# A change to a kernel

A Trainium2 kernel in Tile. Each change is traced through the code before it is run; then its result is given, and at the end why.

## The kernel

This version passes the check below. Lines that stand in the diff are not repeated here, as marked.

~~~python
# ... lines 1 to 24 stand in the diff
@with_exitstack
def tile_two_layers(ctx: ExitStack, tc: tile.TileContext, a: dict, out: bass.AP):
    nc = tc.nc
    x = a["x"]
    B, S, D = x.shape
    TE = a["cond_2048"].shape[1]
# ... lines 31 to 49 stand in the diff
    nc.gpsimd.memset(minus_half, -0.5)
    def load_x(b):
        xt = work.tile([P, NT, D], F32, name="xt", bufs=3)
# ... lines 53 to 156 stand in the diff
        add_h = const.tile([P, NC, B], F32, name=f"add_h{i}")
        for c in range(NC):
            e_ps = bank()
            for s in range(2):
# ... lines 161 to 174 stand in the diff
                add[:, c], scale, col(f"ln{i}y_b", c), shift, ALU.mult, ALU.add
            )
# ... lines 177 to 182 stand in the diff
            st = small.tile([P, 6], F32, name=f"st{i}", tag="st")
# ... lines 184 to 196 stand in the diff
        ps = bank()
        for c in range(NC):
            for t in range(NT):
                nc.tensor.transpose(ps[:, ds(c * S + t * P, P)], src[:, t, ts(c, P)], ident)
        return ps.rearrange("p (c n) -> p c n", c=NC)
    def layer_input(src, i):
# ... lines 203 to 463 stand in the diff
                next(s)
            except StopIteration:
                running.remove(s)
        turn += 1
_INS = [
    "x", "cond_2048", "mask_BxSx1_fk1", "mask_BxS_ff1",
    "L0_cond_ln_w", "L0_cond_ln_b", "L0_cond_Wq", "L0_cond_bq", "L0_cond_Wk", "L0_cond_bk",
    "L0_cond_Wv", "L0_cond_bv", "L0_cond_W_emb", "L0_cond_b_emb", "L0_cond_ln2_w", "L0_cond_ln2_b",
    "L0_cond_W_out", "L0_cond_b_out",
    "L1_cond_norm_w", "L1_cond_norm_b", "L1_cond_q_w", "L1_cond_q_b", "L1_cond_k_w", "L1_cond_k_b",
    "L1_cond_v_w", "L1_cond_v_b", "L1_cond_emb_w", "L1_cond_emb_b", "L1_cond_sb_norm_w",
    "L1_cond_sb_norm_b", "L1_cond_out_w", "L1_cond_out_b",
]
_OUTS = [((32, 256, 256), "float32")]
def kernel(**inputs):
    import numpy as _np
    import concourse.bacc as _bacc
    import concourse.tile as _tile
    from concourse import mybir as _mybir
    from concourse.bass_utils import run_bass_kernel_spmd as _run
    nc = _bacc.Bacc("TRN2", target_bir_lowering=False, num_devices=1)
    arrays, args = {}, {}
    for name in _INS:
        arr = _np.ascontiguousarray(inputs[name])
        arrays[f"in_{name}_dram"] = arr
        args[name] = nc.dram_tensor(
            f"in_{name}_dram", arr.shape, _mybir.dt.from_np(arr.dtype), kind="ExternalInput"
        ).ap()
    shape, dtype = _OUTS[0]
    out = nc.dram_tensor("out_0_dram", shape, _mybir.dt.from_np(_np.dtype(dtype)), kind="ExternalOutput").ap()
    with _tile.TileContext(nc) as tc:
        tile_two_layers(tc, args, out)
    r = _run(nc, [arrays], core_ids=[0])
    return r.results[0]["out_0_dram"]
~~~

## The check

Each version is built for the chip and then run in the instruction-level simulator with its race detector on. The run must end, and the outputs must be finite and agree with the reference within bounds. A version can fail by a data race, a semaphore race, a deadlock, NaN or inf, wrong values, a read of memory that it has not written, or a refusal by the build. The simulator fills memory that was never written with NaN and refuses most reads of bytes that still belong to an earlier tile. Tile gives a tile its slot at its first write; tiles of one tag take their slots in the order in which the code first writes them, while other ready work may be reordered; a deadlock over slots is found when the kernel is built. The race detector takes semaphore waits and drains, with what follows from them, as order. Queue order serves between TensorE's matmuls and transposes, except in the row-tile case below; on another engine it does not order a compute instruction's write after an earlier compute instruction's read, whatever the distance. It also counts as data races, when nothing orders them, two engines on one PSUM bank and 32-partition quadrant, reads included; two matmuls from different row tiles of one tiling mode into one bank and quadrant; and two Pool instructions in which different Q7 cores both read or both write the same 16 partitions, the cores being counted from each operand's start partition. A wait on an engine's compute instruction covers its earlier compute instructions. Most reads of SBUF or PSUM bytes last written under another tensor's name are refused, padding included.

## Change 1, to the kernel above

~~~diff
--- before.py
+++ after.py
@@ -1,24 +1,27 @@
 from contextlib import ExitStack
 import concourse.bass as bass
 import concourse.tile as tile
-from concourse import mybir
+from concourse import bass_isa, mybir
 from concourse.bass import ds, ts
-from concourse.masks import make_block_diagonal, make_identity
+from concourse.masks import make_identity
 from concourse._compat import with_exitstack
 F32 = mybir.dt.float32
+F32R = mybir.dt.float32r
 AF = mybir.ActivationFunctionType
 ALU = mybir.AluOpType
 AX = mybir.AxisListType
 P = 128
 EPS = 1e-5
 MASKED = -1000000.0
-LAG = 7
+LAG = 11
 _VECTORS = [
-    ("ln0_w", 2), ("ln0_b", 2), ("ln0y_w", 2), ("ln0y_b", 2), ("emb0_b", 4),
-    ("ln1_w", 2), ("ln1_b", 2), ("ln1y_w", 2), ("ln1y_b", 2), ("emb1_b", 4),
+    ("ln0_w", "L0_cond_ln_w", 2), ("ln0_b", "L0_cond_ln_b", 2),
+    ("ln0y_w", "L0_cond_ln2_w", 2), ("ln0y_b", "L0_cond_ln2_b", 2), ("emb0_b", "L0_cond_b_emb", 4),
+    ("ln1_w", "L1_cond_norm_w", 2), ("ln1_b", "L1_cond_norm_b", 2),
+    ("ln1y_w", "L1_cond_sb_norm_w", 2), ("ln1y_b", "L1_cond_sb_norm_b", 2), ("emb1_b", "L1_cond_emb_b", 4),
 ]
-_ROW, _at = {"q1_b": 0}, 4
-for _name, _rows in _VECTORS:
+_ROW, _at = {}, 0
+for _name, _, _rows in _VECTORS:
     _ROW[_name] = _at
     _at += _rows
 NROW = _at
@@ -31,19 +34,25 @@
     NT = S // P
     NC = D // P
     NK = TE // P
+    NTOK = B * S // P
+    H1 = 16
     NG = 4
-    NTOK = B * S // P
+    NSLOT = 8
+    MASK_ROWS = slice(3, P, 32)
+    MAX_ROWS = slice(7, P, 32)
     const = ctx.enter_context(tc.tile_pool(name="const", bufs=1))
     work = ctx.enter_context(tc.tile_pool(name="work", bufs=2))
     small = ctx.enter_context(tc.tile_pool(name="small", bufs=4))
+    dram = ctx.enter_context(tc.tile_pool(name="dram", bufs=1, space=bass.MemoryType.DRAM))
     psum = ctx.enter_context(tc.tile_pool(name="psum", bufs=8, space=bass.MemoryType.PSUM))
-    def bank():
-        return psum.tile([P, 512], F32, tag="bank", name="bank")
+    def bank(dtype=F32):
+        return psum.tile([P, 512], dtype, tag="bank", name="bank")
+    def f(ap):
+        return ap.bitcast(F32)
     ident = const.tile([P, P], F32, name="ident")
     make_identity(nc, ident)
-    blocks = const.tile([P, P], F32, name="blocks")
-    make_block_diagonal(nc, blocks, 32)
-    block_ones = blocks.rearrange("p (j l) -> p j l", l=32)[:, :, 0]
+    ident_r = const.tile([P, P], F32R, name="ident_r")
+    nc.vector.tensor_copy(ident_r, ident)
     ones = const.tile([1, P], F32, name="ones")
     nc.gpsimd.memset(ones, 1.0)
     minus_half = const.tile([P, NT], F32, name="minus_half")
@@ -53,104 +62,102 @@
         nc.sync.dma_start(xt, x[b].rearrange("(t p) d -> p t d", p=P))
         return xt
     x_first = load_x(0)
-    m_rows = const.tile([NTOK, 2, P], F32, name="m_rows")
-    nc.sync.dma_start(m_rows[:, 0, :], a["mask_BxSx1_fk1"].rearrange("b (t p) o -> (b t) (p o)", p=P))
-    nc.sync.dma_start(m_rows[:, 1, :], a["mask_BxS_ff1"].rearrange("b (t p) -> (b t) p", p=P))
     rows = const.tile([NROW, P], F32, name="rows")
-    nc.vector.memset(rows, 0.0)
-    nc.vector.memset(rows[0:4, :].rearrange("g (j l) -> g j l", l=32)[:, :, 17], 1.0)
-    nc.sync.dma_start(
-        rows[0:4, :].rearrange("g (j l) -> g j l", l=32)[:, :, 0:16],
-        a["L1_cond_q_b"].rearrange("(g j l) -> g j l", j=4, l=16),
-    )
-    for name, arg in (
-        ("ln0_w", "L0_cond_ln_w"), ("ln0_b", "L0_cond_ln_b"),
-        ("ln0y_w", "L0_cond_ln2_w"), ("ln0y_b", "L0_cond_ln2_b"), ("emb0_b", "L0_cond_b_emb"),
-        ("ln1_w", "L1_cond_norm_w"), ("ln1_b", "L1_cond_norm_b"),
-        ("ln1y_w", "L1_cond_sb_norm_w"), ("ln1y_b", "L1_cond_sb_norm_b"), ("emb1_b", "L1_cond_emb_b"),
-    ):
-        n = a[arg].shape[0] // P
+    for name, arg, n in _VECTORS:
         nc.sync.dma_start(rows[_ROW[name] : _ROW[name] + n, :], a[arg].rearrange("(r p) -> r p", p=P))
-    def load_w(dst, arg):
-        nc.sync.dma_start(dst, a[arg].rearrange("(k p) n -> p k n", p=P))
-    wqv0 = const.tile([P, NC, 2 * D], F32, name="wqv0")
-    load_w(wqv0[:, :, 0:D], "L0_cond_Wq")
-    load_w(wqv0[:, :, D : 2 * D], "L0_cond_Wv")
-    wk0 = const.tile([P, NC, D], F32, name="wk0")
-    load_w(wk0, "L0_cond_Wk")
-    bqv0 = const.tile([1, 2 * D], F32, name="bqv0")
-    nc.sync.dma_start(bqv0[:, 0:D], a["L0_cond_bq"].rearrange("(o n) -> o n", o=1))
-    nc.sync.dma_start(bqv0[:, D : 2 * D], a["L0_cond_bv"].rearrange("(o n) -> o n", o=1))
-    kb0 = const.tile([2, D], F32, name="kb0")
-    nc.vector.memset(kb0, 1.0)
-    nc.sync.dma_start(kb0[1:2, :], a["L0_cond_bk"].rearrange("(o n) -> o n", o=1))
-    cond = work.tile([B, TE], F32, name="cond", tag="p1")
-    nc.sync.dma_start(cond, a["cond_2048"])
-    wemb = [const.tile([P, NK, 2 * D], F32, name=f"wemb{i}") for i in range(2)]
-    load_w(wemb[0], "L0_cond_W_emb")
-    wout = [const.tile([P, NC, D], F32, name=f"wout{i}") for i in range(2)]
-    load_w(wout[0], "L0_cond_W_out")
-    bout = const.tile([P, 2, D], F32, name="bout")
-    for i, arg in enumerate(("L0_cond_b_out", "L1_cond_out_b")):
-        nc.sync.dma_start(bout[:, i, :], a[arg].partition_broadcast(P))
-    wqk1 = [work.tile([P, NC, D], F32, name=f"w{n}", tag="p0") for n in range(2)]
-    load_w(wqk1[0], "L1_cond_q_w")
-    load_w(wqk1[1], "L1_cond_k_w")
-    wv1 = const.tile([P, NC, D], F32, name="wv1")
-    load_w(wv1, "L1_cond_v_w")
-    bv1 = const.tile([1, D], F32, name="bv1")
-    nc.sync.dma_start(bv1, a["L1_cond_v_b"].rearrange("(o n) -> o n", o=1))
-    load_w(wemb[1], "L1_cond_emb_w")
-    load_w(wout[1], "L1_cond_out_w")
-    kb1 = const.tile([2, NG, 4, 32], F32, name="kb1")
-    nc.vector.memset(kb1, 0.0)
-    nc.vector.memset(kb1[:, :, :, 16], 1.0)
-    nc.vector.memset(kb1[0:1, :, :, 16], 0.0)
-    nc.vector.memset(kb1[0:1, :, :, 17], 1.0)
-    nc.sync.dma_start(
-        kb1[1:2, :, :, :].rearrange("o g j l -> o (g j) l")[:, :, 0:16],
-        a["L1_cond_k_b"].rearrange("(o h l) -> o h l", o=1, l=16),
-    )
-    for w in wout:
-        nc.gpsimd.tensor_scalar(w, w, 0.5, None, ALU.mult)
-    wqk1p = const.tile([P, NC, 2, NG * 4, 32], F32, name="wqk1p")
-    nc.gpsimd.memset(wqk1p, 0.0)
-    for n in range(2):
-        for k in range(NC):
-            nc.gpsimd.tensor_copy(
-                wqk1p[:, k, n, :, 0:16], wqk1[n][:, k].rearrange("p (h l) -> p h l", l=16)
-            )
     cols_ps = bank()
     nc.tensor.transpose(cols_ps[:, 0:NROW], rows, ident[:NROW, :NROW])
     cols = const.tile([P, NROW], F32, name="cols")
     nc.vector.tensor_copy(cols, cols_ps[:, 0:NROW])
     def col(name, i=0):
         return cols[:, _ROW[name] + i : _ROW[name] + i + 1]
+    turn_of = [0]
+    def spare(shape, name):
+        turn_of[0] += 1
+        return work.tile(shape, F32, name=name, tag=f"p{turn_of[0] % 4}")
+    def load_w(*args):
+        ws = []
+        for arg in args:
+            w = spare([P, NC, D], "w_raw")
+            nc.sync.dma_start(w, a[arg].rearrange("(k p) n -> p k n", p=P))
+            ws.append(w)
+        return ws
+    def parts(name, ws, engine):
+        n = D * len(ws)
+        hi = const.tile([P, NC, n], F32R, name=f"{name}_hi")
+        lo = const.tile([P, NC, n], F32R, name=f"{name}_lo")
+        for i, w in enumerate(ws):
+            engine.tensor_copy(hi[:, :, ts(i, D)], w)
+            engine.tensor_tensor(lo[:, :, ts(i, D)], w, f(hi[:, :, ts(i, D)]), ALU.subtract)
+        return hi, lo
+    def scaled(ws, name):
+        for w in ws:
+            for k in range(NC):
+                nc.vector.tensor_scalar(w[:, k], w[:, k], col(name, k), None, ALU.mult)
+    def lnb_rep(i):
+        rep = const.tile([P, NC, P], F32, name=f"lnb{i}")
+        for k in range(NC):
+            nc.vector.tensor_copy(rep[:, k], col(f"ln{i}_b", k).to_broadcast([P, P]))
+        return rep
+    def bias_rows(name, ws, rep, args):
+        n = D * len(args)
+        b_row = const.tile([1, n], F32, name=f"{name}_row")
+        for i, arg in enumerate(args):
+            nc.sync.dma_start(b_row[:, ts(i, D)], a[arg].rearrange("(o n) -> o n", o=1))
+        bc = const.tile([P, n], F32, name=name)
+        for i in range(len(args)):
+            ps = bank()
+            for k in range(NC):
+                nc.tensor.matmul(ps[:, 0:D], rep[:, k], ws[i][:, k], start=(k == 0), stop=False)
+            nc.tensor.matmul(ps[:, 0:D], ones, b_row[:, ts(i, D)], start=False, stop=True)
+            nc.vector.tensor_copy(bc[:, ts(i, D)], ps[:, 0:D])
+        return bc
+    rep0 = lnb_rep(0)
+    w_raw = load_w("L0_cond_Wq", "L0_cond_Wv", "L0_cond_Wk")
+    bqvk0 = bias_rows("bqvk0", w_raw, rep0, ("L0_cond_bq", "L0_cond_bv", "L0_cond_bk"))
+    scaled(w_raw, "ln0_w")
+    w0 = parts("w0", w_raw, nc.vector)
+    wout, bout = [], const.tile([P, 2, D], F32, name="bout")
+    def load_out(i, w_arg, b_arg):
+        w = load_w(w_arg)
+        nc.gpsimd.tensor_scalar(w[0], w[0], 0.5, 0.0, ALU.mult, ALU.add)
+        wout.append(parts(f"wout{i}", w, nc.vector))
+        nc.sync.dma_start(bout[:, i, :], a[b_arg].partition_broadcast(P))
+    m_rows = const.tile([NTOK, 2, P], F32, name="m_rows")
+    nc.sync.dma_start(m_rows[:, 0, :], a["mask_BxSx1_fk1"].rearrange("b (t p) o -> (b t) (p o)", p=P))
+    nc.sync.dma_start(m_rows[:, 1, :], a["mask_BxS_ff1"].rearrange("b (t p) -> (b t) p", p=P))
     mcol_ps = bank()
     for i in range(2):
         nc.tensor.transpose(mcol_ps[:, i * NTOK : (i + 1) * NTOK], m_rows[:, i, :], ident[:NTOK, :NTOK])
     mcol = const.tile([P, 2, NTOK], F32, name="mcol")
     nc.vector.tensor_copy(mcol.rearrange("p i n -> p (i n)"), mcol_ps[:, 0 : 2 * NTOK])
-    m_terms = const.tile([NTOK, 2, P], F32, name="m_terms")
-    nc.vector.tensor_scalar(m_terms, m_rows, -1.0, 1.0, ALU.mult, ALU.add)
+    tcol = const.tile([P, NTOK], F32, name="tcol")
+    nc.vector.tensor_scalar(tcol, mcol[:, 0], -1.0, 1.0, ALU.mult, ALU.add)
+    nc.vector.tensor_scalar(tcol, tcol, MASKED, None, ALU.mult)
+    m_terms = work.tile([NTOK, P], F32, name="m_terms", bufs=1)
+    nc.vector.tensor_scalar(m_terms, m_rows[:, 1], -1.0, 1.0, ALU.mult, ALU.add)
     nc.vector.tensor_scalar(m_terms, m_terms, MASKED, None, ALU.mult)
-    def load_terms(b):
-        terms = small.tile([2, NT, 2, P], F32, name="terms", bufs=3)
-        nc.gpsimd.memset(terms, 1.0)
-        for t in range(NT):
-            nc.sync.dma_start(terms[0:1, t], m_terms[b * NT + t : b * NT + t + 1])
-        return terms
-    cond_t = work.tile([B, TE], F32, name="cond_t", tag="p1")
+    t_parts = work.tile([NTOK, 2, P], F32R, name="t_parts", bufs=1)
+    nc.vector.tensor_copy(t_parts[:, 0], m_terms)
+    nc.vector.tensor_tensor(t_parts[:, 1], m_terms, f(t_parts[:, 0]), ALU.subtract)
+    t_dram = dram.tile([2, 2, NTOK, P], F32, name="t_dram")
+    for w in range(2):
+        nc.sync.dma_start(t_dram[w].rearrange("i n p -> n i p"), f(t_parts))
+    cond = spare([B, TE], "cond")
+    nc.sync.dma_start(cond, a["cond_2048"])
+    cond_t = spare([B, TE], "cond_t")
     nc.scalar.activation(cond_t, cond, AF.Tanh, scale=0.5)
-    cond_s = work.tile([B, TE], F32, name="cond_s", tag="p2")
-    nc.vector.scalar_tensor_tensor(cond_s, cond_t, 1.0, cond, ALU.add, ALU.mult)
-    nc.vector.tensor_scalar(cond_s, cond_s, 0.5, None, ALU.mult)
+    nc.vector.scalar_tensor_tensor(cond_t, cond_t, 1.0, cond, ALU.add, ALU.mult)
+    nc.vector.tensor_scalar(cond_t, cond_t, 0.5, None, ALU.mult)
     condT_ps = bank()
     for k in range(NK):
-        nc.tensor.transpose(condT_ps[:, k * B : (k + 1) * B], cond_s[:, ts(k, P)], ident[:B, :B])
+        nc.tensor.transpose(condT_ps[:, k * B : (k + 1) * B], cond_t[:, ts(k, P)], ident[:B, :B])
     condT = const.tile([P, NK, B], F32, name="condT")
     nc.vector.tensor_copy(condT.rearrange("p k b -> p (k b)"), condT_ps[:, 0 : NK * B])
-    def modulation(i):
+    def modulation(i, w_arg):
+        wemb = [spare([P, 2 * D], "wemb") for _ in range(NK)]
+        for k in range(NK):
+            nc.sync.dma_start(wemb[k], a[w_arg][ts(k, P), :])
         mul = const.tile([P, NC, B], F32, name=f"mul{i}")
         add = const.tile([P, NC, B], F32, name=f"add{i}")
         mul_h = const.tile([P, NC, B], F32, name=f"mul_h{i}")
@@ -161,14 +168,14 @@
                 for k in range(NK):
                     nc.tensor.matmul(
                         e_ps[:, s * B : (s + 1) * B],
-                        wemb[i][:, k, ts(s * NC + c, P)],
+                        wemb[k][:, ts(s * NC + c, P)],
                         condT[:, k, :],
                         start=(k == 0),
                         stop=(k == NK - 1),
                     )
-            scale = small.tile([P, B], F32, name="scale")
+            scale = small.tile([P, B], F32, name="scale", bufs=2)
             nc.vector.tensor_scalar(scale, e_ps[:, 0:B], col(f"emb{i}_b", c), 1.0, ALU.add, ALU.add)
-            shift = small.tile([P, B], F32, name="shift")
+            shift = small.tile([P, B], F32, name="shift", bufs=2)
             nc.vector.tensor_scalar(shift, e_ps[:, B : 2 * B], col(f"emb{i}_b", NC + c), None, ALU.add)
             nc.vector.tensor_scalar(mul[:, c], scale, col(f"ln{i}y_w", c), None, ALU.mult)
             nc.vector.scalar_tensor_tensor(
@@ -177,6 +184,38 @@
         nc.vector.tensor_scalar(mul_h, mul, 0.5, None, ALU.mult)
         nc.vector.tensor_scalar(add_h, add, 0.5, None, ALU.mult)
         return mul, add, mul_h, add_h
+    def by_row(ap):
+        return ap.rearrange("p (u w r) -> p w r u", w=2, r=16)
+    def layer1_weights():
+        w_raw = load_w("L1_cond_q_w", "L1_cond_k_w", "L1_cond_v_w")
+        for n in range(2):
+            w = spare([P, NC, D], "w_perm")
+            for k in range(NC):
+                for c in range(NC):
+                    nc.gpsimd.tensor_scalar(
+                        w[:, k, ts(c, P)].rearrange("p (w r u) -> p w r u", w=2, u=4), by_row(w_raw[n][:, k, ts(c, P)]),
+                        1.0, 0.0, ALU.mult, ALU.add,
+                    )
+            w_raw[n] = w
+        b_rows = const.tile([4, 2, P], F32, name="b_rows")
+        for n, arg in enumerate(("L1_cond_q_b", "L1_cond_k_b")):
+            nc.sync.dma_start(b_rows[2 * n : 2 * n + 2, 0], a[arg].rearrange("(c p) -> c p", p=P))
+        nc.vector.tensor_copy(
+            b_rows[:, 1].rearrange("p (w r u) -> p w r u", w=2, u=4), by_row(b_rows[:, 0])
+        )
+        qk_bias = const.tile([P, 4], F32, name="qk_bias")
+        b_ps = bank()
+        for n in range(4):
+            for k in range(NC):
+                nc.tensor.matmul(
+                    b_ps[:, n : n + 1], w_raw[n // NC][:, k, ts(n % NC, P)], col("ln1_b", k), start=(k == 0), stop=(k == NC - 1)
+                )
+        nc.tensor.transpose(b_ps[:, 4:8], b_rows[:, 1], ident[:4, :4])
+        nc.vector.tensor_copy(qk_bias, b_ps[:, 0:4])
+        nc.vector.tensor_tensor(qk_bias, b_ps[:, 4:8], qk_bias, ALU.add)
+        bv1 = bias_rows("bv1", w_raw[2:], lnb_rep(1), ("L1_cond_v_b",))
+        scaled(w_raw, "ln1_w")
+        return parts("w1", w_raw, nc.vector), qk_bias, bv1
     def normalized(src, i):
         mv = small.tile([P, NT, 2], F32, name=f"mv{i}", tag="mv")
         for t in range(NT):
@@ -184,13 +223,15 @@
             nc.vector.bn_stats(st, src[:, t, :])
             nc.vector.bn_aggr(mv[:, t, :], st)
         ve = small.tile([P, NT], F32, name=f"ve{i}", tag="ve")
-        nc.gpsimd.tensor_scalar(ve, mv[:, :, 1], EPS, None, ALU.add)
+        nc.gpsimd.tensor_scalar(ve, mv[:, :, 1], 1.0, EPS, ALU.mult, ALU.add)
         rstd = small.tile([P, NT], F32, name=f"rstd{i}", tag="rstd")
         nc.gpsimd.tensor_tensor(rstd, ve, minus_half, ALU.pow)
-        dst = work.tile([P, NT, D], F32, name=f"nrm{i}", tag="nrm", bufs=4)
-        for t in range(NT):
-            nc.vector.tensor_scalar(
-                dst[:, t, :], src[:, t, :], mv[:, t, 0:1], rstd[:, t : t + 1], ALU.subtract, ALU.mult
+        off = small.tile([P, NT], F32, name=f"off{i}", tag="off")
+        nc.vector.scalar_tensor_tensor(off, mv[:, :, 0], -1.0, rstd, ALU.mult, ALU.mult)
+        dst = work.tile([P, NT, D], F32, name=f"nrm{i}", tag="nrm", bufs=3)
+        for t in range(NT):
+            nc.gpsimd.tensor_scalar(
+                dst[:, t, :], src[:, t, :], rstd[:, t : t + 1], off[:, t : t + 1], ALU.mult, ALU.add
             )
         return dst
     def transposed(src):
@@ -203,261 +244,260 @@
         nrm = normalized(src, i)
         yield
         ps = transposed(nrm)
-        dst = work.tile([P, NC, S], F32, name=f"xnT{i}", tag="xnT", bufs=3)
-        nc.scalar.activation(
-            dst[:, 0], ps[:, 0], AF.Identity, bias=col(f"ln{i}_b", 0), scale=col(f"ln{i}_w", 0)
-        )
-        nc.vector.tensor_scalar(
-            dst[:, 1], ps[:, 1], col(f"ln{i}_w", 1), col(f"ln{i}_b", 1), ALU.mult, ALU.add
-        )
-        return dst
+        hi = work.tile([P, NC, S], F32R, name=f"xh{i}", tag="xh", bufs=2)
+        lo = work.tile([P, NC, S], F32R, name=f"xl{i}", tag="xl", bufs=2)
+        nc.scalar.copy(hi, ps)
+        nc.vector.tensor_tensor(lo, ps, f(hi), ALU.subtract)
+        return hi, lo
+    def project(o, lhs, rhs):
+        n = 0
+        for k in range(NC):
+            for i, j in ((0, 0), (0, 1), (1, 0)):
+                nc.tensor.matmul(o, lhs(i, k), rhs(j, k), start=(n == 0), stop=(n == 3 * NC - 1))
+                n += 1
     def output_block(y, resid, mods, i, b):
         mul, add, mul_h, add_h = mods
-        base = work.tile([P, NT, D], F32, name=f"base{i}", tag="base", bufs=3)
-        for t in range(NT):
-            nc.gpsimd.tensor_tensor(base[:, t, :], resid[:, t, :], bout[:, i, :], ALU.add)
+        base = work.tile([P, NT, D], F32, name=f"base{i}", tag="base", bufs=2)
+        nc.gpsimd.tensor_tensor(base, resid, bout[:, i : i + 1, :].to_broadcast([P, NT, D]), ALU.add)
         nrm = normalized(y, f"{i}y")
         yield
         ps = transposed(nrm)
-        th = work.tile([P, NC, S], F32, name=f"th{i}", tag="th", bufs=3)
-        h = work.tile([P, NC, S], F32, name=f"h{i}", tag="h", bufs=3)
+        th = work.tile([P, NC, S], F32, name=f"th{i}", tag="th", bufs=2)
+        h = work.tile([P, NC, S], F32, name=f"h{i}", tag="h", bufs=2)
         for c in range(NC):
             nc.scalar.activation(
                 th[:, c], ps[:, c], AF.Tanh, bias=add_h[:, c, b : b + 1], scale=mul_h[:, c, b : b + 1]
             )
-            nc.vector.tensor_scalar(
-                h[:, c], ps[:, c], mul[:, c, b : b + 1], add[:, c, b : b + 1], ALU.mult, ALU.add
+            nc.scalar.activation(
+                h[:, c], ps[:, c], AF.Identity, bias=add[:, c, b : b + 1], scale=mul[:, c, b : b + 1]
             )
         nc.vector.scalar_tensor_tensor(h, th, 1.0, h, ALU.add, ALU.mult)
+        hp = [work.tile([P, NC, S], F32R, name=f"h{n}{i}", tag=f"hp{n}", bufs=2) for n in range(2)]
+        nc.gpsimd.tensor_scalar(hp[0], h, 1.0, 0.0, ALU.mult, ALU.add)
+        nc.gpsimd.tensor_tensor(hp[1], h, f(hp[0]), ALU.subtract)
         yield
         o_ps = bank()
         for t in range(NT):
-            for c in range(NC):
-                nc.tensor.matmul(
-                    o_ps[:, ts(t, D)], h[:, c, ts(t, P)], wout[i][:, c, :],
-                    start=(c == 0), stop=(c == NC - 1),
-                )
-        res = work.tile([P, NT, D], F32, name=f"res{i}", tag="res", bufs=3)
+            project(o_ps[:, ts(t, D)], lambda i_, k: hp[i_][:, k, ts(t, P)], lambda j, k: wout[i][j][:, k, :])
+        res = work.tile([P, NT, D], F32, name=f"res{i}", bufs=(3, 2)[i])
         nc.vector.tensor_tensor(res, o_ps.rearrange("p (t d) -> p t d", t=NT), base, ALU.add)
         return res
-    def layer0(xt, terms, mods, b):
-        xnT = yield from layer_input(xt, 0)
-        yield
-        kT_ps = bank()
-        for c in range(NC):
-            o = kT_ps[:, ts(c, S)]
-            nc.tensor.matmul(o, wk0[:, 0, ts(c, P)], xnT[:, 0], start=True, stop=False)
-            nc.tensor.matmul(o, wk0[:, 1, ts(c, P)], xnT[:, 1], start=False, stop=False)
-            nc.tensor.matmul(o, kb0[:, ts(c, P)], terms[:, :, 0, :], start=False, stop=True)
-        kT_ps = kT_ps.rearrange("p (c n) -> p c n", c=NC)
-        nkmax = small.tile([P, NC], F32, name="nkmax")
-        nc.vector.tensor_reduce(nkmax, kT_ps, AX.X, ALU.max, negate=True)
-        ekT = work.tile([P, NC, S], F32, name="ekT")
-        ksum = small.tile([P, NC], F32, name="ksum")
-        for c in range(NC):
-            nc.scalar.activation(
-                ekT[:, c], kT_ps[:, c], AF.Exp, bias=nkmax[:, c : c + 1], accum_out=ksum[:, c : c + 1]
-            )
-        rk = small.tile([P, NC], F32, name="rk")
-        nc.vector.reciprocal(rk, ksum)
-        v = work.tile([P, NT, D], F32, name="v")
+    NBUF = 2
+    att_bufs = [const.tile([P, NC, 4, 33], F32, name=f"att{n}") for n in range(NBUF)]
+    v0_bufs = [const.tile([P, NT, 8, 33], F32, name=f"v0_{n}") for n in range(NBUF)]
+    for n in range(NBUF):
+        nc.gpsimd.memset(att_bufs[n], 0.0)
+        for j in range(4):
+            nc.vector.memset(att_bufs[n][32 * j : 32 * j + 32, :, j, 32], 1.0)
+        nc.gpsimd.memset(v0_bufs[n][:, :, :, 32], 1.0)
+    def layer0(xt, mods, b):
+        att, v = att_bufs[b % NBUF], v0_bufs[b % NBUF]
+        xp = yield from layer_input(xt, 0)
+        yield
+        kk = work.tile([P, NT, D], F32, name="kk")
+        k_ps = bank()
+        for t in range(NT):
+            project(k_ps[:, ts(t, D)], lambda i, k: xp[i][:, k, ts(t, P)], lambda j, k: w0[j][:, k, 2 * D : 3 * D])
+        for t in range(NT):
+            nc.vector.scalar_tensor_tensor(
+                kk[:, t], k_ps[:, ts(t, D)], tcol[:, b * NT + t : b * NT + t + 1], bqvk0[:, 2 * D : 3 * D],
+                ALU.add, ALU.add,
+            )
+        kmax = work.tile([P, D], F32, name="kmax", bufs=1)
+        nc.vector.tensor_tensor(kmax, kk[:, 0], kk[:, 1], ALU.max)
+        kmax_all = work.tile([P, D], F32, name="kmax_all", bufs=1)
+        nc.gpsimd.partition_all_reduce(kmax_all, kmax, P, bass_isa.ReduceOp.max)
+        nc.gpsimd.tensor_tensor(kk, kk, kmax_all.unsqueeze(1).to_broadcast([P, NT, D]), ALU.subtract)
+        nc.scalar.activation(kk, kk, AF.Exp)
         eq = work.tile([P, NT, D], F32, name="eq")
+        vb = work.tile([P, NT, D], F32, name="vb", bufs=1)
+        for t in range(NT):
+            qv_ps = bank()
+            project(qv_ps, lambda i, k: xp[i][:, k, ts(t, P)], lambda j, k: w0[j][:, k, 0 : 2 * D])
+            nc.vector.tensor_tensor(eq[:, t], qv_ps[:, 0:D], bqvk0[:, 0:D], ALU.add)
+            nc.vector.tensor_tensor(vb[:, t], qv_ps[:, D : 2 * D], bqvk0[:, D : 2 * D], ALU.add)
+            nc.gpsimd.tensor_scalar(
+                v[:, t, :, 0:32], vb[:, t].rearrange("p (h l) -> p h l", l=32),
+                mcol[:, 0, ds(b * NT + t, 1)], 0.0, ALU.mult, ALU.add,
+            )
         qmax = small.tile([P, NT, 8], F32, name="qmax")
-        for t in range(NT):
-            qv_ps = bank()
-            nc.tensor.matmul(qv_ps, xnT[:, 0, ts(t, P)], wqv0[:, 0, :], start=True, stop=False)
-            nc.tensor.matmul(qv_ps, xnT[:, 1, ts(t, P)], wqv0[:, 1, :], start=False, stop=False)
-            nc.tensor.matmul(qv_ps, ones, bqv0, start=False, stop=True)
-            qh = qv_ps[:, 0:D].rearrange("p (h l) -> p h l", l=32)
-            nc.vector.tensor_reduce(qmax[:, t, :], qh, AX.X, ALU.max)
-            nc.vector.tensor_tensor(
-                eq[:, t, :].rearrange("p (h l) -> p h l", l=32),
-                qh,
-                qmax[:, t, :].unsqueeze(2).to_broadcast([P, 8, 32]),
-                ALU.subtract,
-            )
-            nc.scalar.activation(
-                v[:, t, :], qv_ps[:, D : 2 * D], AF.Copy, scale=mcol[:, 0, ds(b * NT + t, 1)]
-            )
+        eqh = eq.rearrange("p t (h l) -> p (t h) l", l=32)
+        qmaxh = qmax.rearrange("p t h -> p (t h)")
+        nc.vector.tensor_reduce(qmaxh, eqh, AX.X, ALU.max)
+        nc.gpsimd.tensor_tensor(eqh, eqh, qmaxh.unsqueeze(2).to_broadcast([P, NT * 8, 32]), ALU.subtract)
         nc.scalar.activation(eq, eq, AF.Exp)
         yield
-        ek_ps = bank()
-        for t in range(NT):
-            for c in range(NC):
-                nc.tensor.transpose(ek_ps[:, ds(t * D + c * P, P)], ekT[:, c, ts(t, P)], ident)
-        ek = work.tile([P, NT, D], F32, name="ek")
-        nc.scalar.copy(ek.rearrange("p t d -> p (t d)"), ek_ps)
         eqT_ps = transposed(eq)
         eqT = work.tile([P, NC, S], F32, name="eqT")
         nc.scalar.copy(eqT, eqT_ps)
-        yield
-        att_ps = bank()
-        att = work.tile([P, NC, P], F32, name="att")
+        a_ps = bank()
+        a_ps = a_ps[:, 0 : NC * 33].rearrange("p (c l) -> p c l", c=NC)
         for c in range(NC):
             for t in range(NT):
-                nc.tensor.matmul(
-                    att_ps[:, ts(c, P)], ek[:, t, ts(c, P)], v[:, t, ts(c, P)],
-                    start=(t == 0), stop=(t == NT - 1),
-                )
-        for c in range(NC):
-            nc.vector.scalar_tensor_tensor(
-                att[:, c, :], att_ps[:, ts(c, P)], rk[:, c : c + 1], blocks, ALU.mult, ALU.mult
-            )
-        yield
-        y = work.tile([P, NT, D], F32, name="y0")
+                for j in range(4):
+                    nc.tensor.matmul(
+                        a_ps[32 * j : 32 * j + 32, c, :], kk[:, t, ds(c * P + 32 * j, 32)], v[:, t, 4 * c + j, :],
+                        start=(t == 0), stop=(t == NT - 1),
+                    )
+        rk = small.tile([P, NC], F32, name="rk")
+        nc.vector.reciprocal(rk, a_ps[:, :, 32])
+        for j in range(4):
+            q = slice(32 * j, 32 * j + 32)
+            nc.vector.tensor_tensor(
+                att[q, :, j, 0:32], a_ps[q, :, 0:32], rk[q].unsqueeze(2).to_broadcast([32, NC, 32]), ALU.mult
+            )
+        yield
+        y = work.tile([P, NT, D], F32, name="y0", tag="y")
+        rq = small.tile([P, NT, 8], F32, name="rq")
         for t in range(NT):
             y_ps = bank()
             for c in range(NC):
                 nc.tensor.matmul(
-                    y_ps[:, ts(c, P)], eqT[:, c, ts(t, P)], att[:, c, :], start=True, stop=True
+                    y_ps[:, ts(c, 132)], eqT[:, c, ts(t, P)], att[:, c].rearrange("p j l -> p (j l)"),
+                    start=True, stop=True,
                 )
-                nc.tensor.matmul(
-                    y_ps[:, ds(D + 4 * c, 4)], eqT[:, c, ts(t, P)], block_ones, start=True, stop=True
-                )
-            rq = small.tile([P, 8], F32, name="rq")
-            nc.vector.reciprocal(rq, y_ps[:, D : D + 8])
+            yh = y_ps[:, 0 : 2 * 132].rearrange("p (h l) -> p h l", l=33)
+            nc.vector.reciprocal(rq[:, t], yh[:, :, 32])
             nc.vector.tensor_tensor(
-                y[:, t, :].rearrange("p (h l) -> p h l", l=32),
-                y_ps[:, 0:D].rearrange("p (h l) -> p h l", l=32),
-                rq.unsqueeze(2).to_broadcast([P, 8, 32]),
-                ALU.mult,
+                y[:, t].rearrange("p (h l) -> p h l", l=32), yh[:, :, 0:32],
+                rq[:, t].unsqueeze(2).to_broadcast([P, 8, 32]), ALU.mult,
             )
         yield
         return (yield from output_block(y, xt, mods, 0, b))
-    NBUF = 2
-    va_bufs = [const.tile([P, NT, 16, 32], F32, name=f"va{n}") for n in range(NBUF)]
-    mx_bufs = [const.tile([P, NT, NG, 4, 32], F32, name=f"mx{n}") for n in range(NBUF)]
+    va_bufs = [const.tile([P, NT, H1, 32], F32, name=f"va{n}") for n in range(NBUF)]
+    qs_bufs = [const.tile([P, NSLOT, S], F32R, name=f"qs{n}") for n in range(NBUF)]
+    ks_bufs = [const.tile([P, NSLOT, S], F32R, name=f"ks{n}") for n in range(NBUF)]
+    one_zero = const.tile([4, 2, S], F32, name="one_zero")
+    nc.gpsimd.memset(one_zero[:, 0], 1.0)
+    nc.gpsimd.memset(one_zero[:, 1], 0.0)
     for n in range(NBUF):
         nc.gpsimd.memset(va_bufs[n], 0.0)
         nc.gpsimd.memset(va_bufs[n][:, :, :, 16], 1.0)
-        nc.gpsimd.memset(mx_bufs[n], 0.0)
-    def layer1(xt, terms, mods, b):
-        va, mx = va_bufs[b % NBUF], mx_bufs[b % NBUF]
-        xnT = yield from layer_input(xt, 1)
-        yield
-        qT = work.tile([P, NG, S], F32, name="qT")
-        kT = work.tile([P, NG, S], F32, name="kT")
+        nc.gpsimd.memset(f(qs_bufs[n]), 0.0)
+        nc.gpsimd.memset(f(ks_bufs[n]), 0.0)
+        nc.sync.dma_start(f(qs_bufs[n])[MASK_ROWS], one_zero[:, 0].unsqueeze(1).to_broadcast([4, NSLOT, S]))
+        nc.sync.dma_start(f(ks_bufs[n])[MAX_ROWS], one_zero[:, 0].unsqueeze(1).to_broadcast([4, NSLOT, S]))
+    def place(h):
+        return h % 2, (h % 8) // 2 * NC + h // 8
+    def layer1(xt, mods, weights, b):
+        w1, qk_bias, bv1 = weights
+        va, qs, ks = va_bufs[b % NBUF], qs_bufs[b % NBUF], ks_bufs[b % NBUF]
+        xp = yield from layer_input(xt, 1)
+        yield
+        nc.sync.dma_start(
+            f(ks)[MASK_ROWS],
+            t_dram[:, :, ts(b, NT)].rearrange("w i t p -> (w i) (t p)").unsqueeze(1).to_broadcast([4, NSLOT, S]),
+        )
+        nc.sync.dma_start(f(qs)[MAX_ROWS], one_zero[:, 1].unsqueeze(1).to_broadcast([4, NSLOT, S]))
+        for n, dst, order in ((1, ks, (0, 1, 0)), (0, qs, (0, 0, 1))):
+            ps = bank()
+            for c in range(NC):
+                project(
+                    ps[:, ts(c, S)], lambda i, k: w1[i][:, k, ds(n * D + c * P, P)], lambda j, k: xp[j][:, k],
+                )
+            hi = work.tile([P, NC, S], F32R, name=f"qk_hi{n}", tag="qk_hi", bufs=2)
+            lo = work.tile([P, NC, S], F32R, name=f"qk_lo{n}", tag="qk_lo", bufs=2)
+            for c in range(NC):
+                bias = qk_bias[:, 2 * n + c : 2 * n + c + 1]
+                nc.scalar.activation(hi[:, c], ps[:, ts(c, S)], AF.Identity, bias=bias)
+                nc.vector.scalar_tensor_tensor(
+                    lo[:, c], ps[:, ts(c, S)], bias, f(hi[:, c]), ALU.add, ALU.subtract
+                )
+            for m, part in enumerate(order):
+                nc.sync.dma_start(f(dst)[m:P:4], f((hi, lo)[part]))
+            yield
+        v_ps = bank()
+        bm = work.tile([P, NT, D], F32, name="bm", bufs=1)
+        for t in range(NT):
+            project(v_ps[:, ts(t, D)], lambda i, k: xp[i][:, k, ts(t, P)], lambda j, k: w1[j][:, k, 2 * D : 3 * D])
+            m = mcol[:, 1, ds(b * NT + t, 1)]
+            nc.gpsimd.tensor_scalar(bm[:, t], bv1, m, 0.0, ALU.mult, ALU.add)
+            nc.vector.scalar_tensor_tensor(
+                va[:, t, :, 0:16], v_ps[:, ts(t, D)].rearrange("p (h l) -> p h l", l=16), m,
+                bm[:, t].rearrange("p (h l) -> p h l", l=16), ALU.mult, ALU.add,
+            )
+        yield
+        mx = small.tile([P, 2, NSLOT, NT], F32, name="mx", bufs=2)
+        for s in range(NSLOT):
+            for w in range(2):
+                s_ps = bank()
+                rows = slice(64 * w, 64 * w + 64)
+                for t in range(NT):
+                    nc.tensor.matmul(
+                        s_ps[:, ts(t, S)], qs[rows, s, ts(t, P)], ks[rows, s, :], start=True, stop=True
+                    )
+                nc.vector.tensor_reduce(
+                    mx[:, w, s], s_ps.rearrange("p (t n) -> p t n", t=NT), AX.X, ALU.max, negate=True
+                )
+            if s % 2 == 1:
+                yield
+        mp = small.tile([P, NT, 2, 2, NSLOT], F32R, name="mp", bufs=2)
+        for t in range(NT):
+            nc.vector.tensor_copy(mp[:, t, :, 0], mx[:, :, :, t])
+            nc.vector.tensor_tensor(mp[:, t, :, 1], mx[:, :, :, t], f(mp[:, t, :, 0]), ALU.subtract)
+        m_ps = bank(F32R)
+        for t in range(NT):
+            nc.tensor.transpose(m_ps[0:32, ts(t, P)], mp[:, t].rearrange("p w i s -> p (w i s)"), ident_r)
+        m_row = work.tile([32, S], F32R, name="m_row")
+        nc.scalar.copy(m_row, f(m_ps[0:32, 0:S]))
+        nc.sync.dma_start(f(qs)[MAX_ROWS], f(m_row))
+        yield
+        yield
+        yT = work.tile([P, NG, S], F32, name="yT")
         for g2 in range(NG // 2):
-            k_ps = bank()
-            q_ps = bank()
+            yT_ps = bank()
             for gg in range(2):
                 g = 2 * g2 + gg
-                heads = slice(4 * g, 4 * g + 4)
-                o = k_ps[:, ts(gg, S)]
-                nc.tensor.matmul(o, wqk1p[:, 0, 1, heads, :], xnT[:, 0], start=True, stop=False)
-                nc.tensor.matmul(o, wqk1p[:, 1, 1, heads, :], xnT[:, 1], start=False, stop=False)
-                nc.tensor.matmul(o, kb1[:, g], terms[:, :, 1, :], start=False, stop=True)
-                o = q_ps[:, ts(gg, S)]
-                nc.tensor.matmul(o, wqk1p[:, 0, 0, heads, :], xnT[:, 0], start=True, stop=False)
-                nc.tensor.matmul(o, wqk1p[:, 1, 0, heads, :], xnT[:, 1], start=False, stop=True)
-            nc.vector.tensor_copy(
-                kT[:, 2 * g2 : 2 * g2 + 2, :], k_ps.rearrange("p (g n) -> p g n", g=2)
-            )
-            for gg in range(2):
-                nc.scalar.activation(
-                    qT[:, 2 * g2 + gg, :], q_ps[:, ts(gg, S)], AF.Identity, bias=col("q1_b", 2 * g2 + gg)
-                )
-            yield
-        v_ps = bank()
-        for t in range(NT):
-            o = v_ps[:, ts(t, D)]
-            nc.tensor.matmul(o, xnT[:, 0, ts(t, P)], wv1[:, 0, :], start=True, stop=False)
-            nc.tensor.matmul(o, xnT[:, 1, ts(t, P)], wv1[:, 1, :], start=False, stop=False)
-            nc.tensor.matmul(o, ones, bv1, start=False, stop=True)
-        for t in range(NT):
-            nc.scalar.activation(
-                va[:, t, :, 0:16],
-                v_ps[:, ts(t, D)].rearrange("p (h l) -> p h l", l=16),
-                AF.Copy,
-                scale=mcol[:, 1, ds(b * NT + t, 1)],
-            )
-        qTm = work.tile([P, NG, S], F32, name="qTm")
-        yT = work.tile([P, NG, S], F32, name="yT")
-        quad = [slice(32 * j, 32 * j + 32) for j in range(4)]
-        def maxima(g):
-            s_ps = [bank() for _ in range(4)]
-            for t in range(NT):
+                p = []
                 for j in range(4):
-                    nc.tensor.matmul(
-                        s_ps[j][:, ts(t, S)], qT[quad[j], g, ts(t, P)], kT[quad[j], g, :],
-                        start=True, stop=True,
-                    )
-            for j in range(4):
-                nc.vector.tensor_reduce(
-                    mx[:, :, g, j, 16], s_ps[j].rearrange("p (t n) -> p t n", t=NT),
-                    AX.X, ALU.max, negate=True,
-                )
-        def less_maxima(g):
-            m_ps = bank()
-            for t in range(NT):
-                nc.tensor.transpose(
-                    m_ps[:, ts(t, P)], mx[:, t, g].rearrange("p j l -> p (j l)"), ident
-                )
-            nc.vector.tensor_tensor(qTm[:, g, :], m_ps[:, 0:S], qT[:, g, :], ALU.add)
-        def exponentials(g):
-            s_ps = [bank() for _ in range(4)]
-            for t in range(NT):
-                for j in range(4):
-                    nc.tensor.matmul(
-                        s_ps[j][:, ts(t, S)], kT[quad[j], g, ts(t, P)], qTm[quad[j], g, :],
-                        start=True, stop=True,
-                    )
-            p = [work.tile([P, NT, S], F32, name=f"p{j}") for j in range(4)]
-            for j in range(4):
-                nc.scalar.activation(p[j].rearrange("p t n -> p (t n)"), s_ps[j], AF.Exp)
-            return p
-        def values(g, p):
-            yT_ps = bank()
-            for t in range(NT):
-                for j in range(4):
-                    nc.tensor.matmul(
-                        yT_ps[quad[j], 0:S], va[:, t, 4 * g + j, :], p[j][:, t, :],
-                        start=(t == 0), stop=(t == NT - 1),
-                    )
-            nc.vector.tensor_copy(yT[:, g, :], yT_ps[:, 0:S])
-        yield
-        ps = {}
-        for n in range(NG + 3):
-            if n < NG:
-                maxima(n)
+                    w, s = place(4 * g + j)
+                    rows = slice(64 * w, 64 * w + 64)
+                    s_ps = bank()
+                    for t in range(NT):
+                        nc.tensor.matmul(
+                            s_ps[:, ts(t, S)], ks[rows, s, ts(t, P)], qs[rows, s, :], start=True, stop=True
+                        )
+                    p.append(work.tile([P, NT, S], F32, name=f"p{j}"))
+                    nc.scalar.activation(p[j].rearrange("p t n -> p (t n)"), s_ps, AF.Exp)
                 yield
-            if 0 <= n - 1 < NG:
-                less_maxima(n - 1)
-            if 0 <= n - 2 < NG:
-                ps[n - 2] = exponentials(n - 2)
+                for t in range(NT):
+                    for j in range(4):
+                        nc.tensor.matmul(
+                            yT_ps[32 * j : 32 * j + 32, ts(gg, S)], va[:, t, 4 * g + j, :], p[j][:, t, :],
+                            start=(t == 0), stop=(t == NT - 1),
+                        )
                 yield
-            if 0 <= n - 3 < NG:
-                values(n - 3, ps.pop(n - 3))
-                yield
-        y = work.tile([P, NT, D], F32, name="y1")
+            nc.scalar.copy(yT[:, 2 * g2 : 2 * g2 + 2, :], yT_ps.rearrange("p (g n) -> p g n", g=2))
+        y = work.tile([P, NT, D], F32, name="y1", tag="y")
         for t in range(NT):
             y_ps = bank()
             for g in range(NG):
                 nc.tensor.transpose(y_ps[:, ts(g, P)], yT[:, g, ts(t, P)], ident)
             yh = y_ps.rearrange("p (h l) -> p h l", l=32)
-            rs = small.tile([P, 16], F32, name="rs")
+            rs = small.tile([P, H1], F32, name="rs")
             nc.vector.reciprocal(rs, yh[:, :, 16])
             nc.vector.tensor_tensor(
-                y[:, t, :].rearrange("p (h l) -> p h l", l=16),
-                yh[:, :, 0:16],
-                rs.unsqueeze(2).to_broadcast([P, 16, 16]),
-                ALU.mult,
+                y[:, t].rearrange("p (h l) -> p h l", l=16), yh[:, :, 0:16],
+                rs.unsqueeze(2).to_broadcast([P, H1, 16]), ALU.mult,
             )
         yield
         return (yield from output_block(y, xt, mods, 1, b))
-    def sequence(b, mods):
+    load_out(0, "L0_cond_W_out", "L0_cond_b_out")
+    mods = [modulation(0, "L0_cond_W_emb")]
+    weights1 = layer1_weights()
+    load_out(1, "L1_cond_out_w", "L1_cond_out_b")
+    mods.append(modulation(1, "L1_cond_emb_w"))
+    def sequence(b):
         xt = x_first if b == 0 else load_x(b)
-        terms = load_terms(b)
-        yield
-        x1 = yield from layer0(xt, terms, mods[0], b)
-        yield
-        x2 = yield from layer1(x1, terms, mods[1], b)
-        nc.gpsimd.dma_start(out[b].rearrange("(t p) d -> p t d", p=P), x2)
-    mods = [modulation(0), modulation(1)]
+        yield
+        x1 = yield from layer0(xt, mods[0], b)
+        yield
+        x2 = yield from layer1(x1, mods[1], weights1, b)
+        nc.sync.dma_start(out[b].rearrange("(t p) d -> p t d", p=P), x2)
     running, begun, turn = [], 0, 0
     while begun < B or running:
         if begun < B and turn % LAG == 0:
-            running.append(sequence(begun, mods))
+            running.append(sequence(begun))
             begun += 1
         for s in list(running):
             try:
~~~

### Trace

1. The hunks in order.
 - Header: imports, `F32R`, `LAG` from 7 to 11, `_VECTORS` with argument names, so `NROW` = 24.
 - Setup: a DRAM pool, `bank(dtype)`, `f()` bitcast, `ident_r`; `blocks` goes.
 - Weights: raw weights pass through `spare` (tags p0 to p3 of `work`) and split into F32R `_hi` and `_lo` tiles; `bias_rows`, `lnb_rep`, `tcol`, `t_parts`, `t_dram`.
 - `modulation` loads `NK` tiles of `wemb`; `layer1_weights` permutes q and k.
 - `normalized` writes `dst` on Pool; `layer_input` gives hi and lo; `project` runs three products; `output_block` splits h.
 - `layer0`: k by token, `partition_all_reduce`, 33-wide blocks in `att_bufs` and `v0_bufs`.
 - `layer1`: `qs_bufs`, `ks_bufs` with DMA placement, `mx`, `mp`, `m_row`, scores over 64 rows.
 - The driver drops `terms` and the output DMA moves to sync.

2. Shapes. `_OUTS` gives B = 32, S = D = 256, so NT = NC = 2 and NTOK = 64. TE is not printed. In the old code `wemb` was `[P, NK, 2 * D]` twice in const, 2 KiB times NK each, and `cond` took tags p1 and p2. With TE = 2048 those alone would add about 48 KiB of `wemb` and 24 KiB of tags to a version that sums to about 197 KiB at NK = 4. So NK = 4 is the reading that fits the passing code comfortably.

3. Do the spare tiles deadlock? Turns 1 to 3 are the first weights (p1, p2, p3), 4 and 5 are `cond` and `cond_t` (p0, p1), 6 is the first output weight (p2), 7 to 10 are four `wemb` (p3, p0, p1, p2). Each tag has two slots and the four `wemb` stand on four tags. Turns 11 to 13 are q, k, v (p3, p0, p1); 14 and 15 are the permuted copies (p2, p3). Turn 15 needs a free slot of p3; the matmuls of turn 7 and the copies that read turn 11 both precede it. No cycle here.

4. Do the permuted rows meet `place`? A column p = 32u + 2r + w goes to w*64 + 4r + u. Head h = 8c + 2u + w, and the DMA `f(dst)[m:P:4]` has 32 partitions (w, r) by 8 slots by S, while the source counts (w, r, u), c, n. The slot is 2u + c, equal to `(h % 8) // 2 * NC + h // 8`. Rows 3, 35, 67, 99 hold masks and 7, 39, 71, 103 hold maxima, all with residue 3, which `m` in 0 to 2 never writes. Element counts are equal, 65,536 on both sides. The placement closes.

5. Is the maximum row right? `mp` flattens as (w, i, s): 32 rows, of which 16w + 8i + s lands on row 32(2w+i) + 7, slot s. Hi and lo parts sum under ones in `ks[MAX_ROWS]`. For the first pass `qs[MAX_ROWS]` is cleared by DMA from `one_zero[:, 1]`. It closes.

6. PSUM. In `a_ps` each quadrant j runs its t = 0, 1 group for c = 0 before the start for c = 1 clears the bits, and finished data stays, as the Trainium skill's PSUM page states. In `yT_ps`, gg = 0 finishes before gg = 1. Score banks hold one w each, so different row tiles do not share a bank while it lives. `y_ps` in `layer0` uses 264 columns of 512. No conflict is found.

7. Persistent buffers. `b % NBUF` returns after 22 turns with LAG = 11. From the `ks` mask write to the last read of `qs` there are about 13 yields (2 projections, 1 v, 4 maxima, 2, then 4 groups). The later writer is issued after the reads. `res0` with three slots lives under 33 turns. These close.

8. Unwritten bytes. `att` is zeroed and its column 32 set per quadrant; `v0` column 32 is set and 0:32 is written each time; `qs` and `ks` are zeroed whole. `m_ps[0:32, 0:S]` is all transposed into. Closed.

9. Space: the F32R pairs and the slot buffers are large, so does SBUF hold? Const, bytes per partition:
 - `ident`, `ident_r`, `ones` 1536, `minus_half` 32, `rows` 512, `cols` 96: 2176.
 - `lnb0`, `lnb1` 2048; `w0` 12288; `w1` 12288: 28800.
 - `bqvk0` with row 6144; `bv1` with row 2048; `wout` 8192; `bout` 2048: 47232.
 - `m_rows` 1024, `mcol` 512, `tcol` 256, `condT` 512, mul and add 2048, `b_rows` 1024, `qk_bias` 32: 52640.
 - `att` 2112, `v0` 4224, `va` 8192, `qs` and `ks` 32768, `one_zero` 2048: 101984.

10. Work:
 - `xt` 6144, p0 to p3 16384, `m_terms` 512, `t_parts` 1024: 24064.
 - nrm 6144, xh and xl 8192, base, th and h 12288, hp0 and hp1 8192: 58880.
 - `res0` 6144, `res1` 4096, `kk` 4096, `kmax` and `kmax_all` 2048: 75264.
 - `eq` 4096, `vb` 2048, `eqT` 4096, y 4096: 89600.
 - qk_hi and qk_lo 8192, `bm` 2048, `m_row` 2048, `yT` 8192: 110080.

11. Small: mv, st, ve, rstd, off, `rk` at 128 each are 768; scale and shift 512; `qmax`, `rq`, `rs` 768; `mx` 256; `mp` 512: 2816. The sum is 101984 + 110080 + 2816 = 214880 bytes. The Trainium skill's SBUF page gives 224 KiB less 16 KiB of descriptor scratch, about 208 KiB, or 212992 bytes. The sum is over by 1888 bytes. The count already merges `p{j}` with the spare tags, and all pools stay open on the same `ExitStack`. TE changes only `condT` by a few hundred bytes if smaller, and raises the sum if larger.

12. Another legality question is `f(qs)` filled by memset and DMA as F32 and then read as F32R by matmul. The values are rounded hi and lo parts, zeros and ones; whether the builder accepts the bitcast writers, the Trainium skill does not say, so no weight rests on it.

13. Weighing: no race, cycle, value fault or unwritten read was found. The one fault met is space, by 1888 bytes, certain on every schedule if the limit is 212992. The doubt is the small margin and the "about" in that figure. The forecast is a refusal by the build for lack of SBUF space.

Verdict before the run: the build refuses it (chance of passing: 33 in 100).

### Result

The version was refused by the build.

~~~text
ValueError: Not enough space for pool "small" with 2.75 kb per partition, max_allocated=0 in MemoryType.SB. There was 0.75 kb per partition left
  Pool allocated at kernel.py:45
  line 535, in kernel: tile_two_layers(tc, args, out)
~~~

## Trying a fix

Step 11 found it: its 2816 bytes are pool "small" at 2.75 kb, against 0.75 kb left, so 2 kb is missing where it counted 1888 bytes. `bias_rows` keeps setup rows of 3072 and 1024 bytes in `const`; one reused 1024-byte row must free 3072.

~~~diff
--- before.py
+++ after.py
@@ -102,13 +102,12 @@
     def bias_rows(name, ws, rep, args):
         n = D * len(args)
-        b_row = const.tile([1, n], F32, name=f"{name}_row")
+        bc = const.tile([P, n], F32, name=name)
         for i, arg in enumerate(args):
-            nc.sync.dma_start(b_row[:, ts(i, D)], a[arg].rearrange("(o n) -> o n", o=1))
-        bc = const.tile([P, n], F32, name=name)
-        for i in range(len(args)):
+            b_row = const.tile([1, D], F32, name="b_row", tag="b_row")
+            nc.sync.dma_start(b_row, a[arg].rearrange("(o n) -> o n", o=1))
             ps = bank()
             for k in range(NC):
                 nc.tensor.matmul(ps[:, 0:D], rep[:, k], ws[i][:, k], start=(k == 0), stop=False)
-            nc.tensor.matmul(ps[:, 0:D], ones, b_row[:, ts(i, D)], start=False, stop=True)
+            nc.tensor.matmul(ps[:, 0:D], ones, b_row, start=False, stop=True)
             nc.vector.tensor_copy(bc[:, ts(i, D)], ps[:, 0:D])
         return bc
~~~

The rows shrink from 4096 to 1024 bytes, which frees 3072 against the missing 2048 and leaves about 1 kb. Each row's DMA now waits for the previous row's matmul, which comes earlier in the code and needs nothing that comes later, so no slot cycle arises. What remains is a fault behind the space error: F32R operands written through F32 bitcasts, or the reshaping placement DMAs, neither yet built. Chance of passing: 62 in 100.

The patched version passed the check.

The run confirms that one reused 1024-byte row frees enough space, and that no F32R bitcast or placement DMA behind the error fails the check. The patch cures the fault for the check, but it was not run on a chip. It gives up loading a later bias row before the previous row's matmul has ended. The two `lnb` tiles in `const`, also needed only at setup, are another place to save.

## Why change 1 failed

The rule that pools must fit the partition comes from the message, and the Trainium skill's SBUF page gives about 208 KiB usable. A `bufs=1` tile under its own name in `const` keeps its place for the whole kernel, and a one-partition row still reserves its bytes on all 128 partitions. The version before the change fits because its total is smaller: its tiles add up to 202400 bytes with NK = 4, the value that step 2 infers, against the 214880 that step 11 counts after it.

On a chip. The build refuses this version, so no program exists and nothing reaches a chip.

The trace in hindsight. The forecast of a refusal for lack of SBUF space was right. Steps 9 to 11 decided it, and their bytes for `small` equal the message's.

Steps 11 and 13 are false in the margin, "over by 1888 bytes": 2816 − 768 is 2048, at the precision the message prints. The 160 bytes between are not placed by any printed line; the cause may be the limit or a reservation outside the count.

Step 7's "about 13 yields" is low: 2 + 1 + 4 + 2 + 6 = 15 before the last group's scores, since each group yields twice. That is still under 22 turns.

Step 4 misstates the source column: `by_row` splits it as `(u w r)` with 16 values of r, so it is 32u + 16w + r, not 32u + 2r + w. Its target rows, heads and slots are right, so its conclusion stands.

Step 12's bitcast doubt is settled only as far as the patched version passes the check.

To carry over. When a change adds many persistent tiles near the SBUF limit, add every pool in padded bytes with its buffer counts, counting one-partition rows at full width, and look for setup-only tiles kept in a permanent pool.
